# A change to a kernel

A Trainium2 kernel in raw Bass for eight cores. Each change is traced through the code before it is run; then its result is given, and at the end why.

## The inputs

From the reference program:

~~~python
kernel_name = 'mk_seq_preln_d1_jaxref_2048_1e8b78'
def setup_inputs(seed: int = 0):
    np.random.seed(seed)
    _w = jnp.asarray
    def _L0_attn_setup():
        import jax, jax.numpy as jnp
        import numpy as np
        B, S, D, H, DK, DL, DR = (2, 2048, 2048, 16, 128, 512, 64)
        EPS = 1e-06
        def _rmsnorm(x, w):
            return x * jax.lax.rsqrt(jnp.mean(x * x, axis=-1, keepdims=True) + EPS) * w
        def _rope_tables(seq_len, d):
            quarter = d // 4
            freq = (1.0 / 10000.0) ** jnp.linspace(0.0, 1.0, quarter, dtype=jnp.float32)
            freq = jnp.concatenate([freq, jnp.zeros((quarter,), jnp.float32)])
            theta = jnp.arange(seq_len, dtype=jnp.float32)[:, None] * freq[None, :]
            return (jnp.cos(theta), jnp.sin(theta))
        def _apply_rope(x, cos, sin):
            half = x.shape[-1] // 2
            x1, x2 = (x[..., :half], x[..., half:])
            c = cos[None, None, :, :]
            s = sin[None, None, :, :]
            y1 = x1 * c + x2 * s
            y2 = -x1 * s + x2 * c
            return jnp.concatenate([y1, y2], axis=-1)
        key = jax.random.key(seed)
        ks = jax.random.split(key, 9)
        w = lambda k, sh: jax.random.normal(k, sh, jnp.float32) * 0.02
        return {'x': jax.random.normal(ks[0], (B, S, D), jnp.float32), 'wq': w(ks[1], (D, H * DK)), 'w_kv_down': w(ks[2], (D, DL)), 'w_k_rope': w(ks[3], (DL, H * DR)), 'w_k_nope': w(ks[4], (DL, H * (DK - DR))), 'wv': w(ks[5], (DL, H * DK)), 'wo': w(ks[6], (H * DK, D)), 'q_norm_w': jnp.ones((DK,), jnp.float32), 'k_norm_w': jnp.ones((DK,), jnp.float32)}
    _L0_attn_in = _L0_attn_setup()
    def _L0_ffn_setup():
        import jax, jax.numpy as jnp
        import numpy as np
        D_MODEL = 2048
        D_FF = 8192
        BATCH = 4
        SEQ = 2048
        MAX_EXP = 4
        NUM_BITS = 8
        C_CHUNKS = 2
        SCALE = 0.1
        def _pow2_ternary(key, out_dim, in_dim, max_exp):
            k1, k2 = jax.random.split(key)
            t = jax.random.randint(k1, (out_dim, in_dim), -1, 2).astype(jnp.float32)
            e = jax.random.randint(k2, (out_dim, in_dim), 0, max_exp + 1).astype(jnp.float32)
            return t * jnp.exp2(-e)
        def _lookup_act(h):
            total_bits = NUM_BITS * C_CHUNKS
            qmax = 2 ** (total_bits - 1) - 1
            qmin = -2 ** (total_bits - 1)
            q = jnp.clip(jnp.round(h / SCALE), qmin, qmax)
            return jax.nn.gelu(q * SCALE)
        key = jax.random.key(seed)
        kx, k1, k2 = jax.random.split(key, 3)
        x = jax.random.normal(kx, (BATCH, SEQ, D_MODEL), dtype=jnp.float32)
        W1 = _pow2_ternary(k1, D_FF, D_MODEL, MAX_EXP)
        W2 = _pow2_ternary(k2, D_MODEL, D_FF, MAX_EXP)
        return {'x': x, 'W1': W1, 'W2': W2}
    _L0_ffn_in = _L0_ffn_setup()
    _d = {
        "L0_attn_x": _L0_attn_in["x"],
        "L0_attn_wq": _L0_attn_in["wq"],
        "L0_attn_w_kv_down": _L0_attn_in["w_kv_down"],
        "L0_attn_w_k_rope": _L0_attn_in["w_k_rope"],
        "L0_attn_w_k_nope": _L0_attn_in["w_k_nope"],
        "L0_attn_wv": _L0_attn_in["wv"],
        "L0_attn_wo": _L0_attn_in["wo"],
        "L0_attn_q_norm_w": _L0_attn_in["q_norm_w"],
        "L0_attn_k_norm_w": _L0_attn_in["k_norm_w"],
        "L0_ffn_W1": _L0_ffn_in["W1"],
        "L0_ffn_W2": _L0_ffn_in["W2"],
    }
    _x0 = _d["L0_attn_x"]
    _d["L0_attn_x"] = jax.random.normal(jax.random.fold_in(jax.random.key(seed), 1), (8, 2048, 2048), dtype=_x0.dtype)
    del _x0
    return _d
~~~

## The kernel

This version passes the check below. Parts that the changes do not touch are left out, as marked.

~~~python
import contextlib
import numpy as np
import concourse.bass as bass
import concourse.mybir as mybir
from concourse.alu_op_type import AluOpType as OP
from concourse.bass_utils import run_bass_kernel_spmd
F32 = mybir.dt.float32
BF16 = mybir.dt.bfloat16
AF = mybir.ActivationFunctionType
AX = mybir.AxisListType.X
S, D, H, DK, DL, DFF = 2048, 2048, 16, 128, 512, 8192
M32 = float(np.float32(1.5 * 2 ** 23))
M64 = float(1.5 * 2 ** 52)
PI_LO = float(np.nextafter(np.float32(np.pi), np.float32(0.0)))
INV_2PI = float(np.float32(1.0 / (2.0 * np.pi)))
C2PI_HI = 6.28125
C2PI_LO = float(2.0 * np.pi - 6.28125)
EXP_ROOM = 75.0
LAST = 639
PERM = list(range(0, 16)) + list(range(32, 48)) + list(range(16, 32)) + list(range(48, 128))
FREQ = [float(f) for f in
        np.float32(1.0 / 10000.0) ** np.linspace(0.0, 1.0, 16, dtype=np.float32)]
BASE = 16512
# ... lines 24 to 26 left out
MISC = R34 + 65536
def steps():
    out = []
    for g in range(4):
        for qb in range(4):
            for hh in range(4):
                for kt in range(4 * qb + 4):
                    out.append((g, qb, hh, kt))
    return out
STEPS = steps()
UNIT_END = [n for n, (g, qb, hh, kt) in enumerate(STEPS) if kt == 4 * qb + 3]
def unit_of(n):
    g, qb, hh, kt = STEPS[n]
    return g * 16 + qb * 4 + hh
def diag_of(n):
    g, qb, hh, kt = STEPS[n]
    return kt - 4 * qb
DIAG_UPTO = [sum(1 for m in range(n + 1) if diag_of(m) >= 0) for n in range(640)]
def kb_of(i):
    if i < 6:
        return (-26, -22, -18, -14, -6, -2)[i]
    if i < 8:
        return 4 + 5 * (i - 6)
    if i < 16:
        return 15 + 8 * (i - 8)
    return 80 + 9 * (i - 16)
KB = {kb_of(i): i for i in range(64)}
K_SQ, K_V, K_RED, K_RS = 1, 2, 3, 4
def k_norm(i):
    return kb_of(i) + (6 if i < 6 else 8)
def k_tr(i):
    return kb_of(i) + (8 if i < 6 else 11)
NORM_AT = {k_norm(i): i for i in range(64)}
IT0 = -28
QKV0 = 57
def its_of(n):
    return range(IT0 + 4 * (n - QKV0), IT0 + 4 * (n - QKV0) + 4)
TSEQ = sorted([(k_tr(i), 0, i) for i in range(64)] +
              [(UNIT_END[u] + 6, 1, u) for u in range(64)])
TIDX = {(kind, i): e for e, (it, kind, i) in enumerate(TSEQ)}
TAT = {}
for _e, (_it, _kind, _i) in enumerate(TSEQ):
    TAT.setdefault(_it, []).append((_kind, _i))
QSEQ = [(r // 8, 8 * hf + r % 8) for hf in range(2) for r in range(16)] + \
       [(g, tc) for g in (2, 3) for tc in range(16)]
QEND = [max(n for n in range(64) if QSEQ[n][0] == g) for g in range(4)]
TILES = []
# ... lines 74 to 77 left out
TPOS = {x: m for m, x in enumerate(TILES)}
QBANK = [(0, 1, 4, 5)[TPOS["q", n] % 4] for n in range(64)]
LBANK = [(0, 1, 4, 5)[TPOS["l", i] % 4] for i in range(16)]
LN_TR = {m: m + 2 for m in range(6)} | {9 + 2 * k: 8 + k for k in range(8)}
LN_PREP = {m: m + 3 for m in range(5)} | {6 + 2 * k: 8 + k for k in range(8)}
NPRE, NRING = 4, 12
def w_index(tb, part, k):
    return tb * 128 + part * 64 + k
def a_pos(fc):
    if fc < 16:
        return 32 + fc
    if fc < 48:
        return fc - 16
    return fc
def build_nc():
    nc = bass.Bass("TRN2", target_bir_lowering=False)
    def din(name, shape):
        return nc.dram_tensor(name, shape, F32, kind="ExternalInput").ap()
    x_h = din("x", [S, D])
    wkv_h = din("wkvp", [128, 16, 512])
    wq_h = din("wqp", [4, 128, 16, 512])
    wk_h = din("wkp", [128, 4, 2048])
    wv_h = din("wvp", [128, 4, 2048])
# ... lines 101 to 106 left out
    kwr_h = din("kwr", [1, DK])
    out_h = nc.dram_tensor("out", [S, D], F32, kind="ExternalOutput").ap()
    w1b_h = nc.dram_tensor("w1b", [64, 128, 2048], BF16, kind="Internal").ap()
    w2b_h = nc.dram_tensor("w2b", [64, 128, 2048], BF16, kind="Internal").ap()
    x2_h = nc.dram_tensor("x2s", [S, D], F32, kind="Internal").ap()
    def sb(name, shape, dt, off):
        return nc.alloc_sbuf_tensor_at(name, [128] + shape, dt, offset=off).ap()
    qT = sb("qT", [16, 2048], BF16, R2)
    xa = [sb(f"xa{i}", [2048], F32, R2 + 32768 + 8192 * i) for i in range(3)]
    lna = [sb(f"lna{i}", [2048], BF16, R2 + 57344 + 4096 * i) for i in range(2)]
    tb_pos = sb("tb_pos", [16], F32, R2)
    tb_fr = sb("tb_fr", [16], F32, R2 + 64)
    tb_ang = sb("tb_ang", [16, 16], F32, R2 + 1024)
    tb_u = sb("tb_u", [256], F32, R2 + 2048)
    tb_a = sb("tb_a", [256], F32, R2 + 3072)
    tb_b = sb("tb_b", [256], F32, R2 + 4096)
    tb_k = sb("tb_k", [256], F32, R2 + 5120)
    tb_r = sb("tb_r", [256], F32, R2 + 6144)
    tb_s = sb("tb_s", [256], F32, R2 + 7168)
    tb_h = sb("tb_h", [256], F32, R2 + 8192)
    tb_one = sb("tb_one", [4], F32, R2 + 9216)
    ln1T = sb("ln1T", [16, 16, 128], BF16, R1)
    kT = [sb("kT0", [4, 2048], BF16, R1), sb("kT1", [4, 2048], BF16, R1 + 32896)]
    vt = [sb("v0", [16, 4, 129], BF16, R1 + 16384), sb("v1", [16, 4, 129], BF16, R1 + 49280)]
    xd = [sb(f"xd{i}", [2048], F32, R1 + 8192 * i) for i in range(3)]
    lnd = [sb(f"lnd{i}", [2048], BF16, R1 + 24576 + 4096 * i) for i in range(2)]
    act = sb("act", [64, 512], BF16, R1)
    wpre = [sb(f"wpre{i}", [2048], BF16, R1 + 49152 + 4096 * i) for i in range(NPRE)]
    latT = sb("latT", [4, 2048], BF16, R34)
    wkv = sb("wkv", [16, 512], BF16, R34 + 16384)
    wk = sb("wk", [4, 2048], BF16, R34 + 16384)
    wq = [sb("wq0", [16, 512], BF16, R34 + 32768), sb("wq1", [16, 512], BF16, R34 + 49152)]
    wv = sb("wv", [4, 2048], BF16, R34 + 32768)
    wo = [sb("wo0", [16, 512], BF16, R34 + 49152)] + \
         [sb(f"wo{i}", [16, 512], BF16, R34 + 16384 * (i - 1)) for i in range(1, 4)]
    wr = [sb(f"wr{i}", [2048], BF16, R34 + 4096 * i) for i in range(NRING)]
    xr = [sb(f"xr{i}", [512], F32, R34 + 49152 + 2048 * i) for i in range(8)]
    ident = sb("ident", [128], BF16, MISC)
    tri = sb("tri", [128], BF16, MISC + 256)
    ck = sb("ck", [16, 16], F32, MISC + 512)
    sk = sb("sk", [16, 16], F32, MISC + 1536)
    Z = MISC + 2560
    cq = sb("cq", [16, 2, 16], F32, Z)
    sq = sb("sq", [16, 2, 16], F32, Z + 2048)
    pt = [sb(f"pt{i}", [512], BF16, Z + 1024 * i) for i in range(4)]
    qn = [sb(f"qn{i}", [4, 128], BF16, Z + 4096 + 1024 * i) for i in range(2)]
    avt = [sb(f"avt{i}", [4, 128], BF16, Z + 4096 + 1024 * i) for i in range(2)]
    rt1 = sb("rt1", [4, 2, 16], F32, Z + 6144)
    rt2 = sb("rt2", [4, 2, 16], F32, Z + 6656)
    ktoka = [sb(f"ktoka{i}", [4, 128], BF16, Z + 7168 + 1024 * i) for i in range(2)]
    ktokb = [sb(f"ktokb{i}", [4, 128], BF16, R34 + 49152 + 1024 * i) for i in range(4)]
    ktok = [ktoka[i % 2] if i < 6 else ktokb[i % 4] for i in range(64)]
    KFREE = [None if i < 2 or 6 <= i < 10 else i - 2 if i < 6 else i - 4 for i in range(64)]
    ksq = sb("ksq", [4, 128], F32, Z + 9216)
    t1 = [sb(f"t1{i}", [512], F32, Z + 2048 * i) for i in range(2)]
    t2 = [sb(f"t2{i}", [512], F32, Z + 4096 + 2048 * i) for i in range(2)]
    V0 = Z + 11264
    sqj = sb("sqj", [4, 128], BF16, V0 + 1056)
    bn = [sb(f"bn{i}", [4, 6], F32, V0 + 0 + 96 * i) for i in range(2)]
    mv = [sb(f"mv{i}", [2], F32, V0 + 192 + 32 * i) for i in range(2)]
    sd = [sb(f"sd{i}", [1], F32, V0 + 256 + 32 * i) for i in range(2)]
    rr = [sb(f"rr{i}", [1], F32, V0 + 320 + 32 * i) for i in range(2)]
    nm = [sb(f"nm{i}", [1], F32, V0 + 384 + 32 * i) for i in range(2)]
    qss = [sb(f"qss{i}", [4], F32, V0 + 448 + 32 * i) for i in range(2)]
    qsd = [sb(f"qsd{i}", [4], F32, V0 + 512 + 32 * i) for i in range(2)]
    qr = [sb(f"qr{i}", [4], F32, V0 + 576 + 32 * i) for i in range(2)]
    kss = [sb(f"kss{i}", [4], F32, V0 + 640 + 32 * i) for i in range(2)]
    krs = [sb(f"krs{i}", [4], F32, V0 + 704 + 32 * i) for i in range(2)]
    rl = sb("rl", [4], F32, V0 + 768)
    kwc = sb("kwc", [1], F32, V0 + 800)
    qwc = sb("qwc", [1], F32, V0 + 832)
    nb = sb("nb", [1], F32, V0 + 864)
    eps1 = sb("eps1", [1], F32, V0 + 896)
    eps2 = sb("eps2", [1], F32, V0 + 928)
    epsq = sb("epsq", [1], F32, V0 + 960)
    half = sb("half", [4], F32, V0 + 992)
    kms = sb("kms", [4], F32, V0 + 1024)
    qwb = sb("qwb", [128], F32, Z + 7168)
    kwb = sb("kwb", [128], F32, Z + 7680)
    qkm = sb("qkm", [2], F32, Z + 8192)
    bnd = sb("bnd", [1], F32, Z + 8224)
    def view(ap, off, dims):
        return bass.AP(ap.tensor, ap.offset + off, [[ap.ap[0][0], 128]] + dims)
    with contextlib.ExitStack() as stk:
        bank = [stk.enter_context(nc.psum_tensor(f"b{i}", [128, 512], F32))[:, :]
                for i in range(8)]
        bankh = [b.bitcast(BF16) for b in bank]
        def sem(name):
            return stk.enter_context(nc.semaphore(name))
        def sems(name, n):
            return [stk.enter_context(nc.semaphore(f"{name}{i}")) for i in range(n)]
        d_sm = sem("d_sm")
        d_xa = sems("d_xa", 3)
        d_kv = sem("d_kv")
        d_wq = sems("d_wq", 4)
        d_wk = sem("d_wk")
        d_wv = sem("d_wv")
        d_wo = sems("d_wo", 4)
        d_c = sems("d_c", 16)
        d_xd = sems("d_xd", 3)
        d_xs = sems("d_xs", 3)
        d_w = sems("d_w", NRING)
        d_wp = sems("d_wp", NPRE)
        d_xr = sems("d_xr", 8)
        d_o = sems("d_o", 8)
        s_fill = sem("s_fill")
        s_cst = sem("s_cst")
        s_ang = sem("s_ang")
        s_sin = sem("s_sin")
        s_bnd = sem("s_bnd")
        s_bsq = sem("s_bsq")
        s_nb = sem("s_nb")
        s_ones = sem("s_ones")
        s_st = sem("s_st")
        s_sd = sem("s_sd")
        s_rn = sem("s_rn")
        s_ln = sem("s_ln")
        s_lT = sem("s_lT")
        s_lE = sem("s_lE")
        s_lF = sem("s_lF")
        s_m2 = sem("s_m2")
        s_r2 = sem("s_r2")
        s_n2 = sem("s_n2")
        s_a2 = sem("s_a2")
        s_T2 = sem("s_T2")
        s_E2 = sem("s_E2")
        s_lat = sem("s_lat")
        s_latE = sem("s_latE")
        s_Q = sem("s_Q")
        s_qss = sem("s_qss")
        s_qsd = sem("s_qsd")
        s_qn = sem("s_qn")
        s_qro = sem("s_qro")
        s_qT = sem("s_qT")
        s_qE = sem("s_qE")
        s_K = sem("s_K")
        s_V = sem("s_V")
        s_kc = sem("s_kc")
        s_ksq = sem("s_ksq")
        s_kred = sem("s_kred")
        s_kms = sem("s_kms")
        s_krs = sem("s_krs")
        s_kro = sem("s_kro")
        s_vE = sem("s_vE")
        s_T = sem("s_T")
        s_TE = sem("s_TE")
        s_S = sem("s_S")
        s_exp = sem("s_exp")
        s_msk = sem("s_msk")
        s_av = sem("s_av")
        s_avE = sem("s_avE")
        s_wo = sem("s_wo")
        s_woE = sem("s_woE")
        s_w = sem("s_w")
        s_f1a = sem("s_f1a")
        s_f1b = sem("s_f1b")
        s_gel = sem("s_gel")
        s_f2 = sem("s_f2")
        s_f2E = sem("s_f2E")
        def sync_prog(sy):
            sy.dma_start(out=qwb, in_=bass.AP(qwr_h.tensor, 0, [[0, 128], [1, 128]])
                         ).then_inc(d_sm, 16)
            sy.dma_start(out=xa[0], in_=x_h[0:128, :]).then_inc(d_xa[0], 16)
            for c in range(1, 16):
                if c >= 3:
                    sy.wait_ge(s_ln, c - 2)
                sy.dma_start(out=xa[c % 3], in_=x_h[c * 128:(c + 1) * 128, :]
                             ).then_inc(d_xa[c % 3], 16)
            sy.wait_ge(s_av, 480)
            for c in range(3):
                sy.dma_start(out=xd[c], in_=x_h[c * 128:(c + 1) * 128, :]).then_inc(d_xd[c], 16)
            sy.wait_ge(d_c[0], 128)
            sy.wait_ge(s_av, 640)
            for w in range(NPRE):
                sy.dma_start(out=wpre[w], in_=w1b_h[w]).then_inc(d_wp[w], 16)
            for c in range(16):
                sy.wait_ge(s_woE, 4 * c + 4)
                sy.dma_start(out=x2_h[c * 128:(c + 1) * 128, :], in_=xd[c % 3]
                             ).then_inc(d_xs[c % 3], 16)
                if c + 3 < 16:
                    sy.wait_ge(s_a2, c + 1)
                    sy.wait_ge(d_xs[c % 3], 16 * (c // 3 + 1))
                    sy.dma_start(out=xd[c % 3], in_=x_h[(c + 3) * 128:(c + 4) * 128, :]
                                 ).then_inc(d_xd[c % 3], 16)
            for c in range(3):
                sy.wait_ge(d_xs[c], 16 * len(range(c, 16, 3)))
            sy.wait_ge(s_wo, 64)
            for w in range(NPRE, 512):
                tb, part, k = w // 128, w % 128 // 64, w % 64
                r = w - NPRE
                if tb == 0 and k % 8 == 0:
                    sy.wait_ge(d_c[part * 8 + k // 8], 128)
                if r >= NRING:
                    sy.wait_ge(s_w, w - NRING + 1)
                if part == 1 and k % 16 == 4:
                    dq = k // 16
                    for tcl in range(4):
                        m = (tb * 4 + dq) * 4 + tcl
                        if m >= 8:
                            sy.wait_ge(d_o[m % 8], 16 * (m // 8))
                        row = (tb * 4 + tcl) * 128
                        sy.dma_start(out=xr[m % 8],
                                     in_=x2_h[row:row + 128, dq * 512:(dq + 1) * 512]
                                     ).then_inc(d_xr[m % 8], 16)
                src = (w1b_h if part == 0 else w2b_h)[k]
                sy.dma_start(out=wr[r % NRING], in_=src).then_inc(d_w[r % NRING], 16)
            for i in range(8):
                sy.wait_ge(d_o[i], 16 * 8)
        def gpsimd_prog(g):
            def load_cast(out, in_, sm):
                g.dma_start(out=out, in_=in_, max_dma_last_dim=8192).then_inc(sm, 16)
            def cast_batch(b):
                if b >= 3:
                    g.wait_ge(d_c[b - 3], 128)
                src, dst, k0 = (w1_h, w1b_h, 8 * b) if b < 8 else (w2_h, w2b_h, 8 * (b - 8))
                for k in range(k0, k0 + 8):
                    g.dma_start(out=dst[k], in_=src[k]).then_inc(d_c[b], 16)
            def load_halves(out, in_, sm):
                for p in range(2):
                    load_cast(out[:, 8 * p:8 * p + 8, :], in_[:, 8 * p:8 * p + 8, :], sm)
            load_halves(wq[0], wq_h[0], d_wq[0])
            g.iota(tb_pos, pattern=[[128, 16]], base=0, channel_multiplier=1,
                   allow_small_or_imprecise_dtypes=True)
            for f in range(16):
                g.memset(tb_fr[:, f:f + 1], FREQ[f])
            g.memset(tb_one, 1.0)
            g.memset(eps1, 1e-5)
            g.memset(eps2, 1e-7)
            g.memset(epsq, 1e-6)
            g.memset(half, -0.5)
            g.memset(ident, 1.0)
            g.memset(tri, 1.0).then_inc(s_fill, 1)
            g.wait_ge(s_fill, 1)
            g.affine_select(ident, ident, pattern=[[-1, 128]], compare_op=OP.is_equal, fill=0.0,
                            base=0, channel_multiplier=1)
            g.affine_select(tri, tri, pattern=[[1, 128]], compare_op=OP.is_ge, fill=0.0,
                            base=0, channel_multiplier=-1).then_inc(s_cst, 1)
            g.wait_ge(d_sm, 64)
            g.memset(qwc[0:32, :], 1.0).then_inc(s_cst, 1)
            g.wait_ge(d_wq[0], 32)
            load_halves(wkv, wkv_h, d_kv)
            g.wait_ge(d_kv, 32)
            load_halves(wq[1], wq_h[1], d_wq[1])
            g.wait_ge(s_ln, 16)
            cast_batch(0)
            g.wait_ge(s_Q, 19)
            cast_batch(1)
            g.wait_ge(s_Q, QEND[0] + 1)
            load_halves(wq[0], wq_h[2], d_wq[2])
            g.wait_ge(s_lat, 16)
            load_cast(wk, wk_h, d_wk)
            g.wait_ge(s_Q, QEND[1] + 1)
            load_halves(wq[1], wq_h[3], d_wq[3])
            g.wait_ge(s_Q, 34)
            cast_batch(2)
            g.wait_ge(s_Q, 40)
            cast_batch(3)
            g.wait_ge(s_Q, QEND[2] + 1)
            load_cast(wv, wv_h, d_wv)
            g.wait_ge(s_Q, 53)
            cast_batch(4)
            g.wait_ge(s_Q, 57)
            g.memset(vt[0][:, :, :, 128:129], 1.0).then_inc(s_ones, 1)
            def key_part(it):
                if it - K_SQ in KB:
                    i = KB[it - K_SQ]
                    g.wait_ge(s_kc, i + 1)
                    if i >= 1:
                        g.wait_ge(s_kred, i)
                    g.tensor_tensor(ksq, ktok[i], ktok[i], OP.mult).then_inc(s_ksq, 1)
                if it - K_RS in KB:
                    i = KB[it - K_RS]
                    g.wait_ge(s_kred, i + 1)
                    g.tensor_scalar(kms, kss[i % 2], 128.0 * 1e-6, None, OP.add).then_inc(s_kms, 1)
                    g.wait_ge(s_kms, i + 1)
                    g.tensor_tensor(krs[i % 2], kms, half, OP.pow).then_inc(s_krs, 1)
            for it in range(IT0, 0):
                key_part(it)
            g.wait_ge(s_Q, 64)
            g.memset(vt[1][:, :, :, 128:129], 1.0).then_inc(s_ones, 1)
            for it in range(0, 643):
                key_part(it)
                if it % 43 == 20 and 5 + it // 43 < 16:
                    cast_batch(5 + it // 43)
                if it == 518:
                    g.wait_ge(s_T, TIDX[0, 63] + 1)
                    g.wait_ge(s_V, 64)
                    for q in range(4):
                        load_cast(wo[q], wo_h[q], d_wo[q])
        def rope(v, buf, ct, st, tc):
            xv = view(buf, 0, [[128, 4], [16, 2], [1, 16]])
            v.tensor_tensor(rt1, xv, ct, OP.mult)
            v.tensor_tensor(rt2, xv, st, OP.mult)
            v.drain()
            v.tensor_tensor(buf[:, :, 0:16], rt1[:, :, 0, :], rt2[:, :, 1, :], OP.add)
            return v.tensor_tensor(buf[:, :, 16:32], rt1[:, :, 1, :], rt2[:, :, 0, :], OP.subtract)
        def vector_prog(v):
            v.wait_ge(s_cst, 1)
            v.tensor_scalar(tb_one[:, 1:2], tb_one[:, 0:1], M64, -M64, OP.add, OP.add)
            v.tensor_tensor(tb_ang, view(tb_pos, 0, [[1, 16], [0, 16]]),
                            view(tb_fr, 0, [[0, 16], [1, 16]]), OP.mult)
            v.drain()
            ang = view(tb_ang, 0, [[1, 256]])
            v.tensor_scalar(tb_one[:, 2:3], tb_one[:, 1:2], -1.0, 1.0, OP.mult, OP.add)
            v.tensor_scalar(tb_u, ang, INV_2PI, None, OP.mult)
            v.drain()
            v.tensor_scalar(tb_a, tb_u, M32, -M32, OP.add, OP.add)
            v.tensor_scalar(tb_b, tb_u, M64, -M64, OP.add, OP.add)
            v.drain()
            v.scalar_tensor_tensor(tb_k, tb_a, tb_one[:, 2:3], tb_b, OP.mult, OP.add)
            v.drain()
            v.scalar_tensor_tensor(tb_a, tb_k, -C2PI_HI, ang, OP.mult, OP.add)
            v.drain()
            v.scalar_tensor_tensor(tb_b, tb_k, -C2PI_LO, tb_a, OP.mult, OP.add)
            v.drain()
            v.tensor_scalar(tb_r, tb_b, PI_LO, -PI_LO, OP.min, OP.max).then_inc(s_ang, 1)
            def stats(c):
                v.wait_ge(d_xa[c % 3], 16 * (c // 3 + 1))
                for j in range(4):
                    v.bn_stats(bn[c % 2][:, j, :], xa[c % 3][:, 512 * j:512 * j + 512])
                v.drain()
                v.bn_aggr(mv[c % 2], bn[c % 2]).then_inc(s_st, 1)
            def factors(c):
                v.wait_ge(s_sd, c + 1)
                v.reciprocal(rr[c % 2], sd[c % 2])
                v.drain()
                v.scalar_tensor_tensor(nm[c % 2], mv[c % 2][:, 0:1], -1.0, rr[c % 2],
                                       OP.mult, OP.mult).then_inc(s_rn, 1)
            def ln_copy(c):
                v.wait_ge(s_lT, 2 * c + 1)
                v.tensor_copy(view(ln1T, c * 2048, [[1, 1024]]), bankh[6]).then_inc(s_lE, 1)
            stats(0)
            stats(1)
            factors(0)
            stats(2)
# ... lines 442 to 456 left out
            def bound_squared():
                v.tensor_tensor(qwb, qwb, qwb, OP.mult)
                v.tensor_tensor(kwb, kwb, kwb, OP.mult)
                v.drain()
                v.tensor_reduce(qkm[:, 0:1], qwb, axis=AX, op=OP.max)
                v.tensor_reduce(qkm[:, 1:2], kwb, axis=AX, op=OP.max)
                v.drain()
                v.tensor_tensor(bnd, qkm[:, 0:1], qkm[:, 1:2], OP.mult).then_inc(s_bnd, 1)
            def exp_bias():
                v.wait_ge(s_bsq, 1)
                v.tensor_scalar(nb, nb, -1.0, EXP_ROOM, OP.mult, OP.add)
                v.drain()
                v.tensor_scalar(nb, nb, 0.0, None, OP.min).then_inc(s_nb, 1)
            def q_post(n):
                g, tc = QSEQ[n]
                v.wait_ge(s_qsd, n + 1)
                v.reciprocal(qr[n % 2], qsd[n % 2])
                v.drain()
                if n >= 2:
                    v.wait_ge(s_qT, n - 1)
                v.tensor_tensor(qn[n % 2], view(bank[QBANK[n]], 0, [[128, 4], [1, 128]]),
                                view(qr[n % 2], 0, [[1, 4], [0, 128]]), OP.mult).then_inc(s_qn, 1)
                v.drain()
                rope(v, qn[n % 2], view(cq, tc * 32, [[0, 4], [16, 2], [1, 16]]),
                     view(sq, tc * 32, [[0, 4], [16, 2], [1, 16]]), tc).then_inc(s_qro, 1)
            def q_copy(n):
                g, tc = QSEQ[n]
                v.wait_ge(s_qT, n + 1)
                v.tensor_scalar(qT[:, 4 * g:4 * g + 4, tc * 128:(tc + 1) * 128],
                                view(bankh[2 + n % 2], 0, [[128, 4], [1, 128]]), qwc, None,
                                OP.mult).then_inc(s_qE, 1)
            def key_part(it):
                if it - K_RED in KB:
                    i = KB[it - K_RED]
                    g, kt = i // 16, i % 16
                    if g >= 2 and kt == 0:
                        v.wait_ge(s_av, 160 * (g - 1))
                    v.wait_ge(s_V, i + 1)
# ... lines 495 to 511 left out
            def key_copy(i):
                g, kt = i // 16, i % 16
                v.wait_ge(s_T, TIDX[0, i] + 1)
                v.tensor_scalar(kT[g % 2][:, :, kt * 128:(kt + 1) * 128],
                                view(bankh[7], 0, [[128, 4], [1, 128]]), kwc, None,
                                OP.mult).then_inc(s_TE, 1)
            def out_copy(u):
                g, qb, hh = u // 16, u // 4 % 4, u % 4
                v.wait_ge(s_T, TIDX[1, u] + 1)
                v.tensor_copy(qT[:, 4 * g + hh, qb * 512:(qb + 1) * 512], bankh[7][:, 0:512]
                              ).then_inc(s_TE, 1)
            def key_steps(its):
                for it in its:
                    key_part(it)
                    for kind, i in TAT.get(it, []):
                        key_copy(i)
# ... lines 528 to 548 left out
            def av_out(u):
                b = 2 + 2 * (u % 2)
                if u >= 2:
                    v.wait_ge(s_T, TIDX[1, u - 2] + 1)
                else:
                    v.wait_ge(s_qT, 64)
                v.wait_ge(s_av, UNIT_END[u] + 1)
# ... lines 556 to 563 left out
            for it in range(0, 644):
                if it < 2:
                    q_copy(62 + it)
                if 1 <= it <= 640 and diag_of(it - 1) >= 0:
                    n = it - 1
                    c0 = 128 * diag_of(n)
# ... lines 570 to 575 left out
                for kind, i in TAT.get(it, []):
                    if kind == 0:
                        key_copy(i)
                    else:
                        out_copy(i)
            def factors2(c):
                v.wait_ge(s_r2, c + 1)
                v.reciprocal(rr[c % 2], sd[c % 2])
                v.drain()
                v.scalar_tensor_tensor(nm[c % 2], mv[c % 2][:, 0:1], -1.0, rr[c % 2],
                                       OP.mult, OP.mult).then_inc(s_n2, 1)
            def ln_copy2(c):
                for p in range(2):
                    v.wait_ge(s_T2, 2 * c + p + 1)
                    v.tensor_copy(qT[:, 8 * p:8 * p + 8, c * 128:(c + 1) * 128],
                                  view(bankh[6 + p], 0, [[128, 8], [1, 128]])).then_inc(s_E2, 1)
            for c in range(16):
# ... lines 593 to 602 left out
                if c == 0:
                    out_copy(63)
                else:
                    ln_copy2(c - 1)
                factors2(c)
            def f1_out(tb, fc):
                k = tb * 64 + fc
                v.wait_ge(s_w, w_index(tb, 0, fc) + 1)
                v.tensor_scalar(t1[k % 2], bank[4 * (tb % 2) + fc % 4], M32, -M32, OP.add, OP.add
                                ).then_inc(s_f1a, 1)
                v.drain()
                if k >= 2:
                    v.wait_ge(s_gel, k - 1)
                v.tensor_scalar(t2[k % 2], t1[k % 2], 32767.0, -32768.0, OP.min, OP.max
                                ).then_inc(s_f1b, 1)
            for tb in range(4):
                for fc in range(64):
                    f1_out(tb, fc)
                    if tb == 0 and fc == 3:
                        ln_copy2(15)
                for dq in range(4):
                    b0 = (4 - 4 * (tb % 2)) if dq % 2 == 0 else 4 * (tb % 2)
                    for tcl in range(4):
                        m = (tb * 4 + dq) * 4 + tcl
                        if tcl < 3:
                            v.wait_ge(s_f2, 3 * (tb * 4 + dq) + tcl + 1)
                        else:
                            v.wait_ge(s_w, w_index(tb, 1, dq * 16 + 15) + 1)
                        v.wait_ge(d_xr[m % 8], 16 * (m // 8 + 1))
                        v.tensor_tensor(xr[m % 8], bank[b0 + tcl], xr[m % 8], OP.add
                                        ).then_inc(s_f2E, 1)
        def scalar_prog(s):
# ... lines 635 to 641 left out
            def root(c):
                s.wait_ge(s_st, c + 1)
                s.activation(sd[c % 2], mv[c % 2][:, 1:2], AF.Sqrt, bias=eps1).then_inc(s_sd, 1)
            def apply(c):
                s.wait_ge(s_rn, c + 1)
                if c >= 2:
                    s.wait_ge(s_lT, 2 * (c - 2) + 2)
                s.activation(lna[c % 2], xa[c % 3], AF.Identity, scale=rr[c % 2], bias=nm[c % 2]
                             ).then_inc(s_ln, 1)
            def ln_copy(c):
                s.wait_ge(s_lT, 2 * c + 2)
                s.activation(view(ln1T, c * 2048 + 1024, [[1, 1024]]), bankh[7], AF.Copy
                             ).then_inc(s_lF, 1)
# ... lines 655 to 662 left out
            def key_part(it):
                if it in KB:
                    i = KB[it]
                    s.wait_ge(s_K, i + 1)
                    if KFREE[i] is not None:
                        s.wait_ge(s_T, TIDX[0, KFREE[i]] + 1)
                    s.activation(view(ktok[i], 0, [[1, 512]]), bank[6], AF.Copy
                                 ).then_inc(s_kc, 1)
            def latent_copy(i):
                tb, dl = i // 4, i % 4
                s.wait_ge(s_lat, i + 1)
                s.activation(latT[:, dl, tb * 512:tb * 512 + 512], bank[LBANK[i]], AF.Copy
                             ).then_inc(s_latE, 1)
            def q_root(n):
                s.wait_ge(s_Q, n + 1)
                if n >= 2:
                    s.wait_ge(s_qn, n - 1)
                for hh in range(4):
                    a = s.activation(sqj[:, hh, :], bank[QBANK[n]][:, hh * 128:(hh + 1) * 128],
                                     AF.Square, accum_out=qss[n % 2][:, hh:hh + 1])
                a.then_inc(s_qss, 1)
                s.wait_ge(s_qss, n + 1)
                s.activation(qsd[n % 2], qss[n % 2], AF.Sqrt, scale=1.0 / 128.0, bias=epsq
                             ).then_inc(s_qsd, 1)
            for m, (kind, n) in enumerate(TILES):
                if m in LN_PREP:
                    root(LN_PREP[m])
                if kind == "l":
                    latent_copy(n)
                else:
                    if n == 33:
                        s.wait_ge(s_bnd, 1)
                        s.activation(nb, bnd, AF.Sqrt, scale=128.0).then_inc(s_bsq, 1)
                    if n >= QKV0:
                        key_part(its_of(n)[0])
                        key_part(its_of(n)[1])
                    q_root(n)
                if m in LN_PREP:
                    apply(LN_PREP[m])
                if m in LN_TR:
                    ln_copy(LN_TR[m])
                if kind == "q" and n >= QKV0:
                    key_part(its_of(n)[2])
                    key_part(its_of(n)[3])
            s.wait_ge(s_nb, 1)
            s.wait_ge(s_qro, 64)
            for it in range(0, 643):
                if it <= LAST:
                    c0 = 128 * max(diag_of(it), 0)
                    s.wait_ge(s_S, it + 1)
                    s.activation(pt[it % 4][:, c0:512], bank[it % 2][:, c0:512], AF.Exp, bias=nb
                                 ).then_inc(s_exp, 1)
                key_part(it)
            for c in range(16):
                s.wait_ge(s_m2, c + 1)
                s.activation(sd[c % 2], mv[c % 2][:, 1:2], AF.Sqrt, scale=0.01, bias=eps2
                             ).then_inc(s_r2, 1)
                s.wait_ge(s_n2, c + 1)
                if c >= 2:
                    s.wait_ge(s_T2, 2 * (c - 2) + 2)
                s.activation(lnd[c % 2], xd[c % 3], AF.Identity, scale=rr[c % 2], bias=nm[c % 2]
                             ).then_inc(s_a2, 1)
            for tb in range(4):
                for fc in range(64):
                    s.wait_ge(s_f1b, tb * 64 + fc + 1)
                    s.activation(act[:, a_pos(fc), :], t2[fc % 2], AF.Gelu_apprx_tanh, scale=0.1
                                 ).then_inc(s_gel, 1)
                for dq in range(4):
                    for tcl in range(4):
                        m = (tb * 4 + dq) * 4 + tcl
                        row = (tb * 4 + tcl) * 128
                        s.wait_ge(s_f2E, m + 1)
                        s.dma_start(out=out_h[row:row + 128, dq * 512:(dq + 1) * 512],
                                    in_=xr[m % 8]).then_inc(d_o[m % 8], 16)
        def tensor_prog(t):
            def ln_t(c):
                t.wait_ge(s_ln, c + 1)
                for p in range(2):
                    if c >= 1:
                        t.wait_ge(s_lE if p == 0 else s_lF, c)
                    for i in range(8):
                        dc = 8 * p + i
                        tr = t.transpose(bankh[6 + p][:, i * 128:(i + 1) * 128],
                                         lna[c % 2][:, dc * 128:(dc + 1) * 128], ident)
                    tr.then_inc(s_lT, 1)
            def bank_free(m):
                if m >= 4:
                    kind, k = TILES[m - 4]
                    if kind == "q":
                        t.wait_ge(s_qn, k + 1)
                    else:
                        t.wait_ge(s_latE, k + 1)
            def latent(tb, dl):
                i = tb * 4 + dl
                bank_free(TPOS["l", i])
                for dc in range(16):
                    mm = t.matmul(bank[LBANK[i]], wkv[:, dc, dl * 128:(dl + 1) * 128],
                                  ln1T[:, 4 * tb:4 * tb + 4, dc, :],
                                  start=(dc == 0), stop=(dc == 15))
                mm.then_inc(s_lat, 1)
            def q_mm(n, part=range(16)):
                g, tc = QSEQ[n]
                if tc == 0:
                    t.wait_ge(d_wq[g], 32)
                if g == 0:
                    t.wait_ge(s_lE, tc + 1)
                    t.wait_ge(s_lF, tc + 1)
                bank_free(TPOS["q", n])
                for dc in part:
                    mm = t.matmul(bank[QBANK[n]], ln1T[:, tc, dc, :], wq[g % 2][:, dc, :],
                                  start=(dc == 0), stop=(dc == 15))
                if part[-1] == 15:
                    mm.then_inc(s_Q, 1)
            def q_t(n):
                t.wait_ge(s_qro, n + 1)
                if n >= 2:
                    t.wait_ge(s_qE, n - 1)
                for hh in range(4):
                    tr = t.transpose(bankh[2 + n % 2][:, hh * 128:(hh + 1) * 128],
                                     qn[n % 2][:, hh, :], ident)
                tr.then_inc(s_qT, 1)
            def key_part(it):
                if it in KB:
                    i = KB[it]
                    if i == 0:
                        t.wait_ge(d_wk, 16)
                        t.wait_ge(s_latE, 16)
                        t.wait_ge(s_lE, 16)
                        t.wait_ge(s_lF, 16)
                    else:
                        t.wait_ge(s_vE, i)
                    g, kt = i // 16, i % 16
                    for dl in range(4):
                        mm = t.matmul(bank[6], latT[:, dl, kt * 128:(kt + 1) * 128],
                                      wk[:, dl, g * 512:(g + 1) * 512],
                                      start=(dl == 0), stop=(dl == 3))
                    mm.then_inc(s_K, 1)
                if it - K_V in KB:
                    i = KB[it - K_V]
                    if i == 0:
                        t.wait_ge(d_wv, 16)
                    t.wait_ge(s_kc, i + 1)
                    g, kt = i // 16, i % 16
                    for dl in range(4):
                        mm = t.matmul(bank[6], latT[:, dl, kt * 128:(kt + 1) * 128],
                                      wv[:, dl, g * 512:(g + 1) * 512],
                                      start=(dl == 0), stop=(dl == 3))
                    mm.then_inc(s_V, 1)
            def key_t(i):
                e = TIDX[0, i]
                if e >= 1:
                    t.wait_ge(s_TE, e)
                t.wait_ge(s_kro, i + 1)
                for hh in range(4):
                    tr = t.transpose(bankh[7][:, hh * 128:(hh + 1) * 128], ktok[i][:, hh, :],
                                     ident)
                tr.then_inc(s_T, 1)
            def out_t(u):
                t.wait_ge(s_TE, TIDX[1, u])
                t.wait_ge(s_avE, 2 * u + 2)
                for qc in range(4):
                    tr = t.transpose(bankh[7][:, qc * 128:(qc + 1) * 128], avt[u % 2][:, qc, :],
                                     ident)
                tr.then_inc(s_T, 1)
            def key_steps(its):
                for it in its:
                    key_part(it)
                    for kind, i in TAT.get(it, []):
                        key_t(i)
            t.wait_ge(s_cst, 1)
            for c in range(2):
                ln_t(c)
            for m, (kind, n) in enumerate(TILES):
                if kind == "l":
                    if n == 0:
                        t.wait_ge(d_kv, 32)
                    latent(n // 4, n % 4)
                elif n < QKV0:
                    q_mm(n)
                else:
                    q_mm(n, range(0, 8))
                    key_steps(its_of(n)[0:2])
                    q_mm(n, range(8, 16))
                if m in LN_TR:
                    ln_t(LN_TR[m])
                if kind == "q" and n >= 2:
                    q_t(n - 2)
                if kind == "q" and n >= QKV0:
                    key_steps(its_of(n)[2:4])
            t.wait_ge(s_ones, 2)
            def score(n):
                g, qb, hh, kt = STEPS[n]
                c0 = 128 * max(diag_of(n), 0)
                if hh == 0 and kt >= 4 * qb:
                    t.wait_ge(s_TE, TIDX[0, 16 * g + kt] + 1)
                if n >= 2:
                    t.wait_ge(s_exp, n - 1)
                else:
                    t.wait_ge(s_qn, 61 + n)
                if n == 480:
                    t.wait_ge(s_qE, 64)
                t.matmul(bank[n % 2][:, c0:512], kT[g % 2][:, hh, kt * 128:(kt + 1) * 128],
                         qT[:, 4 * g + hh, qb * 512 + c0:(qb + 1) * 512],
                         start=True, stop=True).then_inc(s_S, 1)
            def weigh(n):
                g, qb, hh, kt = STEPS[n]
                u, j = unit_of(n), diag_of(n)
                b = 2 + 2 * (u % 2)
                if kt == 0 and u >= 2:
                    t.wait_ge(s_avE, 2 * (u - 2) + 2)
                elif kt == 0:
                    t.wait_ge(s_qE, 64)
                if hh == 0 and kt >= 4 * qb:
                    t.wait_ge(s_vE, 16 * g + kt + 1)
                if j >= 0:
                    t.wait_ge(s_msk, DIAG_UPTO[n])
                else:
                    t.wait_ge(s_exp, n + 1)
                for qc in range(max(j, 0), 4):
                    mm = t.matmul(bank[b + qc // 2][:, (qc % 2) * 129:(qc % 2) * 129 + 129],
                                  pt[n % 4][:, qc * 128:(qc + 1) * 128], vt[g % 2][:, kt, hh, :],
                                  start=(kt == 0 and qc % 2 == 0), stop=(j == qc and qc % 2 == 1))
                mm.then_inc(s_av, 1)
            for it in range(0, 644):
# ... lines 887 to 891 left out
                for kind, i in TAT.get(it, []):
                    if kind == 0:
                        key_t(i)
                    else:
                        out_t(i)
                if 0 <= it - 3 <= LAST:
                    weigh(it - 3)
            def wo_mm(c, dq):
                wi = 4 * c + dq
                if c == 0:
                    t.wait_ge(d_wo[dq], 16)
                if wi == 2:
                    t.wait_ge(s_avE, 2 * 62 + 2)
                if wi >= 4:
                    t.wait_ge(s_woE, wi - 3)
                for h in range(16):
                    mm = t.matmul(bank[wi % 4], qT[:, h, c * 128:(c + 1) * 128], wo[dq][:, h, :],
                                  start=(h == 0), stop=(h == 15))
                mm.then_inc(s_wo, 1)
            def ln_t2(c):
                t.wait_ge(s_a2, c + 1)
                if c == 0:
                    t.wait_ge(s_vE, 64)
                for p in range(2):
                    if c >= 1:
                        t.wait_ge(s_E2, 2 * (c - 1) + p + 1)
                    for i in range(8):
                        dc = 8 * p + i
                        tr = t.transpose(bankh[6 + p][:, i * 128:(i + 1) * 128],
                                         lnd[c % 2][:, dc * 128:(dc + 1) * 128], ident)
                    tr.then_inc(s_T2, 1)
            for c in range(16):
# ... lines 924 to 927 left out
                if c == 0:
                    out_t(63)
                else:
                    ln_t2(c - 1)
            def wait_weight(w):
                if w < NPRE:
                    t.wait_ge(d_wp[w], 16)
                    return wpre[w]
                r = w - NPRE
                t.wait_ge(d_w[r % NRING], 16 * (r // NRING + 1))
                return wr[r % NRING]
            def f1_mm(tb, fc):
                w = w_index(tb, 0, fc)
                wt = wait_weight(w)
                if fc == 0:
                    t.wait_ge(s_E2, 8 if tb == 0 else 32)
                if fc >= 4:
                    t.wait_ge(s_f1a, tb * 64 + fc - 3)
                elif tb == 0:
                    t.wait_ge(s_woE, 61 + fc)
                else:
                    t.wait_ge(s_f2E, ((tb - 1) * 4 + 2) * 4 + fc + 1)
                for dc in range(16):
                    mm = t.matmul(bank[4 * (tb % 2) + fc % 4], wt[:, dc * 128:(dc + 1) * 128],
                                  qT[:, dc, tb * 512:(tb + 1) * 512],
                                  start=(dc == 0), stop=(dc == 15))
                mm.then_inc(s_w, 1)
            def f2_bank_free(tb, dq, tcl):
                if dq == 0:
                    if tb == 0:
                        t.wait_ge(s_E2, 32)
                    else:
                        t.wait_ge(s_f2E, ((tb - 1) * 4 + 3) * 4 + tcl + 1)
                elif dq == 1:
                    t.wait_ge(s_f1a, tb * 64 + 61 + tcl)
                else:
                    t.wait_ge(s_f2E, (tb * 4 + dq - 2) * 4 + tcl + 1)
            def f2_mm(tb, dq, fq):
                w = w_index(tb, 1, dq * 16 + fq)
                wt = wait_weight(w)
                b0 = (4 - 4 * (tb % 2)) if dq % 2 == 0 else 4 * (tb % 2)
                def one(fs, tcl):
                    fc = fq * 4 + fs
                    if fc == 0:
                        f2_bank_free(tb, dq, tcl)
                    if dq == 0 and tcl == 0:
                        t.wait_ge(s_gel, tb * 64 + fc + 1)
                    col = a_pos(fc)
                    return t.matmul(bank[b0 + tcl], act[:, col, tcl * 128:(tcl + 1) * 128],
                                    wt[:, fs * 512:(fs + 1) * 512],
                                    start=(fc == 0), stop=(fc == 63))
                if fq < 15:
                    for fs in range(4):
                        for tcl in range(4):
                            mm = one(fs, tcl)
                else:
                    for tcl in range(4):
                        for fs in range(4):
# ... lines 986 to 989 left out
            for tb in range(4):
                for fc in range(64):
                    f1_mm(tb, fc)
                    if tb == 0 and fc == 3:
                        ln_t2(15)
                for dq in range(4):
# ... lines 996 to 1004 left out
_NC_CACHE = None
def kernel(L0_attn_x, L0_attn_wq, L0_attn_w_kv_down, L0_attn_w_k_rope,
# ... lines 1007 to 1010 left out
    x = np.asarray(L0_attn_x, dtype=f32)
    wq = np.asarray(L0_attn_wq, dtype=f32).reshape(D, H, DK)[:, :, PERM].reshape(D, H * DK)
    wkv = np.asarray(L0_attn_w_kv_down, dtype=f32)
    wkr = np.asarray(L0_attn_w_k_rope, dtype=f32).reshape(DL, H, 64)
# ... lines 1015 to 1023 left out
    shared = dict(
        wkvp=c(wkv.reshape(16, 128, 512).transpose(1, 0, 2)),
        wqp=c(wq.reshape(16, 128, 4, 512).transpose(2, 1, 0, 3)),
        wkp=c(wk.reshape(4, 128, 2048).transpose(1, 0, 2)),
        wvp=c(wv.reshape(4, 128, 2048).transpose(1, 0, 2)),
# ... lines 1029 to 1033 left out
    if _NC_CACHE is None:
        _NC_CACHE = build_nc()
# ... lines 1036 to 1040 left out
~~~

## The check

Each version is built for the chip and then run in the instruction-level simulator with its race detector on. The run must end, and the outputs must be finite and agree with the reference within bounds. A version can fail by a data race, a semaphore race, a deadlock, NaN or inf, wrong values, a read of memory that it has not written, or a refusal by the build. The simulator fills memory that was never written with NaN and refuses most reads of bytes that still belong to an earlier tile.

## Change 1, to the kernel above

~~~diff
--- before.py
+++ after.py
@@ -199,6 +199,7 @@
         d_xa = sems("d_xa", 3)
         d_kv = sem("d_kv")
         d_wq = sems("d_wq", 4)
+        d_wqf = sem("d_wqf")
         d_wk = sem("d_wk")
         d_wv = sem("d_wv")
         d_wo = sems("d_wo", 4)
@@ -268,7 +269,9 @@
                          ).then_inc(d_sm, 16)
             sy.dma_start(out=xa[0], in_=x_h[0:128, :]).then_inc(d_xa[0], 16)
             for c in range(1, 16):
-                if c >= 3:
+                if c < 3:
+                    sy.wait_ge(d_wqf if c == 1 else d_wq[0], 16)
+                else:
                     sy.wait_ge(s_ln, c - 2)
                 sy.dma_start(out=xa[c % 3], in_=x_h[c * 128:(c + 1) * 128, :]
                              ).then_inc(d_xa[c % 3], 16)
@@ -324,7 +327,8 @@
             def load_halves(out, in_, sm):
                 for p in range(2):
                     load_cast(out[:, 8 * p:8 * p + 8, :], in_[:, 8 * p:8 * p + 8, :], sm)
-            load_halves(wq[0], wq_h[0], d_wq[0])
+            load_cast(wq[0][:, 0:8, :], wq_h[0][:, 0:8, :], d_wqf)
+            load_cast(wq[0][:, 8:16, :], wq_h[0][:, 8:16, :], d_wq[0])
             g.iota(tb_pos, pattern=[[128, 16]], base=0, channel_multiplier=1,
                    allow_small_or_imprecise_dtypes=True)
             for f in range(16):
@@ -343,7 +347,7 @@
                             base=0, channel_multiplier=-1).then_inc(s_cst, 1)
             g.wait_ge(d_sm, 64)
             g.memset(qwc[0:32, :], 1.0).then_inc(s_cst, 1)
-            g.wait_ge(d_wq[0], 32)
+            g.wait_ge(s_ln, 4)
             load_halves(wkv, wkv_h, d_kv)
             g.wait_ge(d_kv, 32)
             load_halves(wq[1], wq_h[1], d_wq[1])
@@ -762,13 +766,17 @@
                 mm.then_inc(s_lat, 1)
             def q_mm(n, part=range(16)):
                 g, tc = QSEQ[n]
-                if tc == 0:
+                if n == 0:
+                    t.wait_ge(d_wqf, 16)
+                elif tc == 0:
                     t.wait_ge(d_wq[g], 32)
                 if g == 0:
                     t.wait_ge(s_lE, tc + 1)
                     t.wait_ge(s_lF, tc + 1)
                 bank_free(TPOS["q", n])
                 for dc in part:
+                    if n == 0 and dc == 8:
+                        t.wait_ge(d_wq[0], 16)
                     mm = t.matmul(bank[QBANK[n]], ln1T[:, tc, dc, :], wq[g % 2][:, dc, :],
                                   start=(dc == 0), stop=(dc == 15))
                 if part[-1] == 15:
~~~

### Trace

1. The diff, hunk by hunk.
 - Hunk 1 adds one semaphore, `d_wqf`.
 - Hunk 2, sync queue: before the loads of `xa[1]` and `xa[2]` it adds waits on `d_wqf` (c == 1) and `d_wq[0]` (c == 2), each for 16. From c == 3 the `s_ln` wait is as before.
 - Hunk 3, GpSimd: the two halves of `wq[0]` now signal different semaphores: chunks 0-7 signal `d_wqf`, chunks 8-15 signal `d_wq[0]`.
 - Hunk 4, GpSimd: `wait_ge(d_wq[0], 32)` before the `wkv` load becomes `wait_ge(s_ln, 4)`.
 - Hunk 5, TensorE `q_mm`: n == 0 waits `d_wqf` for 16 at its start and `d_wq[0]` for 16 before dc == 8; other tiles with tc == 0 keep the wait for 32.

2. Semaphore supply. Data semaphores: 1+3+1+4+1+1+4+16+3+3+12+4+8+8 = 69. The `s_` names printed come to 54. The total was 123 and is now 124. The Trainium skill gives 256 hardware semaphores per NeuronCore, of which some are reserved, and the new name likely fits.

3. Counts on the split semaphores. `load_cast` issues one `g.dma_start(...).then_inc(sm, 16)`. So `d_wqf` ends at 16 and `d_wq[0]` ends at 16, where it used to end at 32. Does any wait still ask `d_wq[0]` for 32? GpSimd's was removed by hunk 4. In `q_mm`, `elif tc == 0: t.wait_ge(d_wq[g], 32)` must be tested against `QSEQ`. For hf=0: n=0 is (0,0), n=7 is (0,7), n=8 is (1,0), n=15 is (1,7). For hf=1: n=16 is (0,8), n=24 is (1,8). Then n=32 is (2,0) and n=48 is (3,0). Pairs with tc == 0 are n = 0, 8, 32, 48, with g = 0, 1, 2, 3. Only n=0 has g=0, and it takes the first branch. Groups 1, 2 and 3 are still loaded by `load_halves` and reach 32. No printed wait asks for a value that is never reached.

4. Could a wait be met by the wrong increment? Each of the two semaphores has exactly one DMA, so 16 can only mean that this DMA is complete. The Trainium skill warns that two DMAs in flight on one semaphore can fill each other's counts and that only the full 16 means landed; with one DMA per semaphore that hazard is absent. Sync waiting on the same semaphores only reads them.

5. The bytes of `wq[0]`. Writers: the first DMA writes `wq[0][:, 0:8, :]`, the second `wq[0][:, 8:16, :]`. Reader: `t.matmul(bank[QBANK[n]], ln1T[:, tc, dc, :], wq[g % 2][:, dc, :], ...)`. At n=0, dc=0..7 read the first half after `d_wqf` reaches 16; dc=8..15 read the second half after `d_wq[0]` reaches 16. A middle trip, n=5, has no weight wait, but TensorE has already passed both waits in program order during n=0, so all 16 chunks are covered. n=16 is the same. The next writer, `load_halves(wq[0], wq_h[2], d_wq[2])`, waits for `s_Q >= QEND[0]+1`, which is 24, after the last g=0 tile. Both the read and the overwrite are ordered.

6. A wait in the middle of the accumulation group. At dc == 8 TensorE stalls between matmuls with start and stop both false. Nothing clears the bank in between: `bank_free` was already passed, the bank is not read until `s_Q` rises, and the only other matmuls on the queue follow in order. `part` is the default `range(16)`, since n=0 is below QKV0, so dc == 8 is visited and `part[-1] == 15` still signals `s_Q`.

7. Sync's new waits. Does the source of `d_wqf` wait for anything that sync supplies later? GpSimd's first two instructions are now the two `load_cast` calls, with no wait ahead of them. They complete on their own. Sync then loads `xa[1]`, `xa[2]`, and at c=3 waits `s_ln >= 1`, which needs only chunk 0, loaded before any wait. `qwb` is also issued before these waits, so GpSimd's `wait_ge(d_sm, 64)` is not held back by hunk 2. The buffers `xa[1]` and `xa[2]` have no earlier user, so later issue creates no hazard.

8. The main question: can `s_ln` reach 4 without `wkv`? GpSimd holds back `wkv` and, behind it, `wq[1]`, until `apply(3)` finishes. In the scalar tile loop `LN_PREP[0] = 3`, so `root(3)` and `apply(3)` stand in iteration m=0, with the post-processing of `TILES[0]` between them. If `TILES[0]` were a latent tile, `latent_copy(0)` would wait for `s_lat`, TensorE for `d_kv` and GpSimd for `s_ln`: a cycle. The lines that build `TILES` (74 to 77) are left out, so the order has to come from elsewhere.

9. Deducing the order. `latent(0, dl)` reads `ln1T[:, 0:4, dc, :]`, chunks 0 to 3, yet waits only on `d_kv` and `bank_free`. Chunk 3 is transposed by TensorE after tile m=1 (`LN_TR[1] = 3`). So a latent tile at m=0 or m=1 would read bytes not yet written, and the version before the change passes. The waits that cover chunk 3's copies, `s_lE` and `s_lF` >= 4, stand in `ln_t(4)` after tile m=2 (`LN_TR[2] = 4`) and again in `q_mm` at n=3. Therefore the first tile is a query tile and l0 comes later. `QSEQ[0] = (0,0)`; with another query tile first, `q_root` would wait for `s_qss >= n + 1` after a single increment. Tile 0 is q0.

10. The chain to `s_ln = 4`, by hand. `apply(0)` and `apply(1)` feed `ln_t(0)` and `ln_t(1)`; the vector and scalar copies raise `s_lE` and `s_lF`. `q_mm(0)` needs `d_wqf`, `s_lE >= 1`, `s_lF >= 1`, `d_wq[0]`: all independent of `wkv`. `q_root(0)` waits `s_Q >= 1`. `apply(3)` waits `s_rn >= 4` and `s_lT >= 4`, the latter from `ln_t(0)` and `ln_t(1)`. `stats(3)` waits `d_xa[0] >= 32`, loaded by sync after `s_ln >= 1`. The chain closes without `d_kv`. The early `apply` calls and the rest of the vector order lie in omitted parts of `scalar_prog` and `vector_prog`; the changed names do not show a dependence on `wkv` there.

11. What the removed GpSimd wait protected. It only spaced the DMAs. Now `s_ln >= 4` comes after `q_root(0)` on the scalar queue, which waits `s_Q >= 1`, which follows both weight waits. So `wq[0]` has landed before `wkv` is issued, as before. `wkv` at R34+16384 spans 16384 bytes up to R34+32768, where `wq[0]` starts, with no overlap. `s_cst`'s second increment precedes the new wait, so qwc's readers are unaffected.

12. After `s_ln >= 4`: `wkv`, then `wait_ge(d_kv, 32)`, then `wq[1]`, then `s_ln >= 16`. Applies 4 to 7 sit at m=1..4; any that stands behind a latent tile now waits on a `wkv` load already issued. q8 needs `wq[1]`, which needs only `d_kv`. No back edge appears.

13. Weighing. The riskiest access is the dc = 8..15 read of `wq[0]`, closed by `t.wait_ge(d_wq[0], 16)` at dc == 8. The riskiest wait is `s_ln >= 4`, closed by the tile order in step 9. No fault is found; the residual risk is in unseen lines that might wait on `d_wq[0]` or bring `wkv` ahead. The forecast is a pass.

Verdict before the run: it passes the check (chance of passing: 92 in 100).

### Result

The version passed the check. It also gave the right result on a Trainium2 chip.

## Why change 1 passed

A near version failed with a semaphore race:

~~~text
SemaphoreRace: SP (I-171) waits for semaphore $105 d_wq0 >= 16, which can be met by Pool (I-1435) (incremented it to 16) and also by Pool (I-1436) (incremented it to 32): on hardware the wait may pass after either.
~~~

From that version to this one:

~~~diff
--- before.py
+++ after.py
@@ -200,4 +200,5 @@
         d_kv = sem("d_kv")
         d_wq = sems("d_wq", 4)
+        d_wqf = sem("d_wqf")
         d_wk = sem("d_wk")
         d_wv = sem("d_wv")
@@ -270,5 +271,5 @@
             for c in range(1, 16):
                 if c < 3:
-                    sy.wait_ge(d_wq[0], 16 * c)
+                    sy.wait_ge(d_wqf if c == 1 else d_wq[0], 16)
                 else:
                     sy.wait_ge(s_ln, c - 2)
@@ -327,5 +328,6 @@
                 for p in range(2):
                     load_cast(out[:, 8 * p:8 * p + 8, :], in_[:, 8 * p:8 * p + 8, :], sm)
-            load_halves(wq[0], wq_h[0], d_wq[0])
+            load_cast(wq[0][:, 0:8, :], wq_h[0][:, 0:8, :], d_wqf)
+            load_cast(wq[0][:, 8:16, :], wq_h[0][:, 8:16, :], d_wq[0])
             g.iota(tb_pos, pattern=[[128, 16]], base=0, channel_multiplier=1,
                    allow_small_or_imprecise_dtypes=True)
@@ -765,5 +767,7 @@
             def q_mm(n, part=range(16)):
                 g, tc = QSEQ[n]
-                if tc == 0:
+                if n == 0:
+                    t.wait_ge(d_wqf, 16)
+                elif tc == 0:
                     t.wait_ge(d_wq[g], 32)
                 if g == 0:
@@ -772,4 +776,6 @@
                 bank_free(TPOS["q", n])
                 for dc in part:
+                    if n == 0 and dc == 8:
+                        t.wait_ge(d_wq[0], 16)
                     mm = t.matmul(bank[QBANK[n]], ln1T[:, tc, dc, :], wq[g % 2][:, dc, :],
                                   start=(dc == 0), stop=(dc == 15))
~~~

The place most easily broken is the new wait of the sync queue before `xa[1]`, which is meant to fire after the first half of `wq[0]` has landed. The near version wrote `sy.wait_ge(d_wq[0], 16 * c)` while both halves from `load_halves(wq[0], wq_h[0], d_wq[0])` were in flight on one semaphore. At c == 1 the value 16 could be reached after either DMA. That is the message: SP (I-171) waits for `d_wq0 >= 16`, which Pool (I-1435) or Pool (I-1436) can meet.

The deciding rule is in the message, and the Trainium skill agrees: with two DMAs in flight on one semaphore and neither ordered after the other, only the full total says what landed. The earlier kernel used only waits for 32 there.

This version gives each half its own semaphore, `d_wqf` and `d_wq[0]`, so each 16 has a single source. The consumers follow: at n == 0 `q_mm` waits `d_wqf` for 16, then `d_wq[0]` for 16 before dc == 8. No printed wait still asks `d_wq[0]` for 32, because GpSimd's wait for it is gone and n = 0 is the only tile with g == 0 and tc == 0. `s_ln >= 4` can be reached without `wkv`, since the tile order must begin with q0; the lines that build `TILES` are left out.

The trace in hindsight. The forecast was right. Step 4 decided it: one DMA per semaphore, so 16 has one meaning; it named the hazard that the near version then showed. Step 3 is what rules out a hang at 32.

One step is false in a detail. Step 7 says that `s_ln >= 1` needs only chunk 0, but the vector queue runs `stats(1)`, which waits for `xa[1]`, before `factors(0)`, so chunk 1 is needed as well. There is still no cycle, because sync issues `xa[1]` before its wait at c == 3 and holds it only for `d_wqf`. Recounted: 69 plus 54 semaphores, 124 with the new one; `QEND[0]+1` is 24; `s_lT >= 4` for `apply(3)`.

Steps 8 to 10 rested on left-out lines: the `TILES` order was inferred, and parts of `scalar_prog` and `vector_prog` were unseen. The pass settles that no cycle through `s_ln >= 4` exists in this build. The chip run, reported as right, covers the chip.

To carry over. When a wait is added for the first of several DMAs in flight on one semaphore, check that its value can be reached only by that DMA; if the DMAs are then split over semaphores, recount every wait that asked for the old total.
